# A change to a kernel

A Trainium2 kernel in raw Bass. Each change is traced through the code before it is run; then its result is given, and at the end why.

## The inputs

From the reference program:

~~~python
kernel_name = 'mk_audio_tower_d2_tok_audfeat768_r4_a696b9'
~~~

The reference program's inputs, by name, type and shape:

~~~text
x: float32 [64, 90, 750]
L0_tok_W: float32 [192, 1440]
L0_tok_b: float32 [192]
L0_attn_qkv_weight: float32 [576, 192]
L0_attn_qkv_bias: float32 [576]
L0_attn_proj_weight: float32 [192, 192]
L0_attn_proj_bias: float32 [192]
L0_ffn_gate_w: float32 [192, 4]
L0_ffn_gate_b: float32 [4]
L0_ffn_gate_center: float32 [4]
L0_ffn_w1: float32 [4, 192, 768]
L0_ffn_b1: float32 [4, 768]
L0_ffn_w2: float32 [4, 768, 192]
L0_ffn_b2: float32 [4, 192]
L1_attn_wq: float32 [192, 192]
L1_attn_bq: float32 [192]
L1_attn_wk: float32 [192, 192]
L1_attn_bk: float32 [192]
L1_attn_wv: float32 [192, 192]
L1_attn_bv: float32 [192]
L1_attn_w1: float32 [96, 12]
L1_attn_b1: float32 [96]
L1_attn_w2: float32 [12, 8]
L1_attn_b2: float32 [12]
L1_attn_w3: float32 [48, 1]
L1_attn_b3: float32 [48]
L1_attn_w4: float32 [12, 4]
L1_attn_b4: float32 [12]
L1_ffn_Wg: float32 [192, 8]
L1_ffn_bg: float32 [8]
L1_ffn_W1: float32 [8, 192, 768]
L1_ffn_b1: float32 [8, 768]
L1_ffn_W2: float32 [8, 768, 192]
L1_ffn_b2: float32 [8, 192]
~~~

## The kernel

This version passes the check below. Parts that the changes do not touch are left out, as marked.

~~~python
from contextlib import ExitStack
import concourse.bass as bass
from concourse import mybir
F32 = mybir.dt.float32
F32R = mybir.dt.float32r
I32 = mybir.dt.int32
U32 = mybir.dt.uint32
ALU = mybir.AluOpType
ACT = mybir.ActivationFunctionType
AX = mybir.AxisListType
B, CH, T_IN = 64, 90, 750
PATCH, N = 16, 46
C = 192
CA, CB = C // 2, C // 2
TOK = B * N
GB = 8
G = B // GB
GT = GB * N
H, HD = 12, 16
PAIRS = H // 2
PB = PAIRS // 2
NN = 2 * N
# ... lines 23 to 28 stand in the diff
RT = G * Q3
TILES0 = (TOK + 4 * 127) // 128
TILES1 = (2 * TOK + 8 * 127) // 128
def seg(block):
    return (slice(0, CA), CA) if block == 0 else (slice(CA, C), CB)
class Tower:
    def __init__(self, nc, inp, out):
        self.nc, self.inp, self.out = nc, inp, out
        self.used = []
    def semaphore(self, scope, name):
        handle = scope.enter_context(self.nc.semaphore(name))
        self.used.append(handle)
        return handle
    def clear_semaphores(self):
        with self.nc.Block() as block:
            @block.gpsimd
            def _(pool):
# ... lines 46 to 94 stand in the diff
        HB = GB // 2
        with ExitStack() as ctx:
            sb = lambda name, shape, dt=F32: ctx.enter_context(nc.sbuf_tensor(name, shape, dt))
            sem = lambda name: self.semaphore(ctx, name)
            w_nat = sb("tok_w", [96, 2, CH * PATCH])
            wT_high, wT_low = sb("tok_wT_high", [96, PATCH, C], F32R), sb("tok_wT_low", [96, PATCH, C], F32R)
            bias = sb("tok_bias", [128, 2])
            xs = [sb(f"x_half{a}", [96, HB, N * PATCH]) for a in range(2)]
            high = [sb(f"x_high{i}", [96, GB, N * PATCH], F32R) for i in range(2)]
            low = [sb(f"x_low{i}", [96, GB, N * PATCH], F32R) for i in range(2)]
            psT = [ctx.enter_context(nc.psum_tensor(f"tok_psT{i}", [128, 512], F32)) for i in range(2)]
            psY = [[ctx.enter_context(nc.psum_tensor(f"tok_y{i}{k}", [128, 512], F32)) for k in range(2)]
                   for i in range(2)]
            w_in, b_in = sem("tok_w_in"), sem("tok_b_in")
# ... lines 109 to 115 stand in the diff
            y_done = [sem(f"y_done{i}") for i in range(2)]
            y_kept_act = [sem(f"y_kept_act{i}") for i in range(2)]
            y_kept_dve = [sem(f"y_kept_dve{i}") for i in range(2)]
            block = ctx.enter_context(nc.Block())
            half = lambda a: slice(HB * a, HB * a + HB)
            @block.sync
            def _(sp):
                sp.dma_start(w_nat[:, :, :], inp["L0_tok_W"].rearrange("(h e) f -> e h f", h=2)).then_inc(w_in, 16)
                sp.dma_start(bias[0:CA, 0:1], inp["L0_tok_b"][0:CA].rearrange("(e a) -> e a", a=1)).then_inc(b_in, 16)
                sp.dma_start(bias[0:CB, 1:2], inp["L0_tok_b"][CA:C].rearrange("(e a) -> e a", a=1)).then_inc(b_in, 16)
                for a in range(2):
                    sp.wait_ge(padded, a + 1)
                    sp.dma_start(xs[a][0:CH, :, :], x_d[HB * a:HB * a + HB].rearrange("b c t -> c b t")).then_inc(x_in[a], 16)
                with sp.Fori(0, G - 1) as g:
                    for a in range(2):
                        sp.wait_ge(split_done[a], g + 1)
                        sp.dma_start(xs[a][0:CH, :, :], x_d[bass.ds((g + 1) * GB + HB * a, HB)].rearrange("b c t -> c b t"))\
# ... lines 133 to 142 stand in the diff
                        pe.wait_ge(wT_made, k - 1)
                    for j in range(4):
                        p, side = 2 * k + j // 2, j % 2
                        src = w_nat[:, side, :].rearrange("e (c p) -> e p c", p=PATCH)[:, p, :]
                        mm = pe.transpose(psT[k % 2][0:CH, 96 * j:96 * j + 96], src, self.ident[0:96, 0:96])
                    mm.then_inc(turned, 1)
                pe.wait_ge(wT_made, PATCH // 2)
                for s in range(2):
                    pe.sem_inc(y_done[s], 1)
                with pe.Fori(0, G // 2) as i:
                    for s in range(2):
# ... lines 154 to 157 left out
                        for n, (w, x) in enumerate(parts):
                            for k in range(2):
                                cols, rows = seg(k)
                                for p in range(PATCH):
                                    mm = pe.matmul(psY[s][k][0:rows, 0:GT], w[:, p, cols], x[:, :, p:N * PATCH:PATCH],
# ... lines 163 to 165 left out
                split(0, 0)
                with eng.Fori(0, G // 2 - 1) as i:
                    split(i, 1)
                    keep(i, 0)
                    split(i + 1, 0)
                    keep(i, 1)
                split(G // 2 - 1, 1)
                keep(G // 2 - 1, 0)
                keep(G // 2 - 1, 1)
# ... lines 175 to 180 stand in the diff
                dve.wait_ge(wT_padded, 2)
                for k in range(PATCH // 2):
                    dve.wait_ge(wT_high_made, k + 1)
                    dve.tensor_tensor(two_weights(wT_low, k), psT[k % 2][0:CH, 0:384], two_weights(wT_high, k).bitcast(F32),
                                      ALU.subtract).then_inc(wT_made, 1)
                dve.wait_ge(b_in, 32)
                for s in range(2):
                    dve.sem_inc(y_kept_dve[s], 1)
                def split(i, s):
                    for a in range(2):
                        dve.wait_ge(high_made[s], i * 2 + a + 1)
                        dve.tensor_tensor(low[s][:, half(a), :], xs[a][:, :, :], high[s][:, half(a), :].bitcast(F32),
# ... lines 193 to 195 left out
                def keep(i, s):
                    dve.wait_ge(y_done[s], i + 2)
                    dve.tensor_scalar(hT[1][0:CB, bass.ds((i * 2 + s) * GT, GT)], psY[s][1][0:CB, 0:GT],
                                      bias[0:CB, 1:2], None, ALU.add).then_inc(y_kept_dve[s], 1)
                over_groups(dve, split, keep)
            @block.scalar
            def _(act):
                act.wait_ge(wT_padded, 2)
                for k in range(PATCH // 2):
                    act.wait_ge(turned, k + 1)
                    act.activation(two_weights(wT_high, k), psT[k % 2][0:CH, 0:384], ACT.Copy).then_inc(wT_high_made, 1)
                act.wait_ge(b_in, 32)
                for s in range(2):
                    act.sem_inc(y_kept_act[s], 1)
                def split(i, s):
                    act.wait_ge(y_done[s], i + 1)
                    for a in range(2):
                        act.wait_ge(x_in[a], (i * 2 + s) * 16 + 16)
                        act.activation(high[s][:, half(a), :], xs[a][:, :, :], ACT.Copy).then_inc(high_made[s], 1)
                def keep(i, s):
                    act.wait_ge(y_done[s], i + 2)
                    act.activation(hT[0][:, bass.ds((i * 2 + s) * GT, GT)], psY[s][0][0:CA, 0:GT], ACT.Identity,
                                   bias=bias[0:CA, 0:1]).then_inc(y_kept_act[s], 1)
                over_groups(act, split, keep)
    def layernorm(self, name):
        nc, hT, xT = self.nc, self.hT, self.xT
        SLOTS = 4
        TC, TT = GT // 4, 4
        with ExitStack() as ctx:
            sb = lambda n, shape, dt=F32: ctx.enter_context(nc.sbuf_tensor(f"{name}_{n}", shape, dt))
            sem = lambda n: self.semaphore(ctx, f"{name}_{n}")
# ... lines 227 to 231 left out
            psM = [ctx.enter_context(nc.psum_tensor(f"{name}_mean{s}", [128, 512], F32)) for s in range(SLOTS)]
            psV = [ctx.enter_context(nc.psum_tensor(f"{name}_var{s}", [128, 512], F32)) for s in range(SLOTS)]
            zeroed, mean, centred, squared = sem("zeroed"), sem("mean"), sem("centred"), sem("squared")
            var, rooted, inverted, spread, normed = sem("var"), sem("rooted"), sem("inverted"), sem("spread"), sem("normed")
            block = ctx.enter_context(nc.Block())
# ... lines 237 to 239 left out
            def _(pe):
                pe.sem_inc(spread, SLOTS)
                pe.sem_inc(var, SLOTS)
                with pe.Fori(0, G // SLOTS) as i:
                    for s in range(SLOTS):
                        pe.wait_ge(centred, 2 * turn(i, s, 0) + 2)
                        for k in range(2):
                            mm = pe.matmul(psM[s][0:CA, 0:GT], self.mean_w[0:CA, 0:CA],
                                           hT[k][0:CA, bass.ds((i * SLOTS + s) * GT, GT)], start=(k == 0), stop=(k == 1))
                        mm.then_inc(mean, 1)
                    for s in range(SLOTS):
                        pe.wait_ge(squared, turn(i, s, 1) + 1)
                        pe.wait_ge(normed, 2 * turn(i, s, 0) + 2)
                        for t in range(TT):
                            for k in range(2):
                                mm = pe.matmul(psV[s][0:TC, GT + t:GT + t + 1], sq[s][:, k, TC * t:TC * t + TC],
                                               self.mean_w[0:CA, 0:1], start=(k == 0), stop=(k == 1))
                        mm.then_inc(var, 1)
                    for s in range(SLOTS):
                        pe.wait_ge(inverted, 2 * turn(i, s, 1) + 2)
                        pe.matmul(psV[s][0:CA, 0:GT], self.ones[0:96, 0:CA], diag[s][:, :, :], start=True, stop=True)\
                          .then_inc(spread, 1)
            @block.vector
            def _(dve):
# ... lines 264 to 267 left out
                with dve.Fori(0, G // SLOTS) as i:
# ... lines 269 to 275 left out
                    for s in range(SLOTS):
# ... lines 277 to 280 left out
                        dve.tensor_tensor(diag[s][0:TC, :, :],
                                          self.ident[0:TC, 0:TC].rearrange("p (a t) -> p a t", a=1).to_broadcast([TC, TT, TC]),
                                          inv[s][:, :].rearrange("p (t a) -> p t a", a=1).to_broadcast([TC, TT, TC]),
                                          ALU.mult).then_inc(inverted, 1)
                    for s in range(SLOTS):
                        dve.wait_ge(spread, turn(i, s, 1) + 1)
                        for k in range(2):
                            dve.tensor_tensor(xT[k][0:CA, bass.ds((i * SLOTS + s) * GT, GT)], cen[s][:, k, :],
                                              psV[s][0:CA, 0:GT], ALU.mult).then_inc(normed, 1)
            @block.gpsimd
            def _(pool):
                for s in range(SLOTS):
                    pool.memset(diag[s][64:96, :, :], 0.0).then_inc(zeroed, 1)
            @block.scalar
            def _(act):
                act.sem_inc(squared, SLOTS)
                act.sem_inc(rooted, SLOTS)
                with act.Fori(0, G // SLOTS) as i:
                    for s in range(SLOTS):
                        act.wait_ge(centred, 2 * turn(i, s, 1) + 2)
                        act.wait_ge(var, turn(i, s, 0) + 1)
                        act.activation(sq[s][:, :, :], cen[s][:, :, :], ACT.Square).then_inc(squared, 1)
                    for s in range(SLOTS):
                        act.wait_ge(var, turn(i, s, 1) + 1)
                        act.wait_ge(inverted, 2 * turn(i, s, 0) + 2)
                        act.activation(dev[s][:, :], psV[s][0:TC, GT:GT + TT], ACT.Sqrt, bias=self.eps[0:TC, 0:1])\
                           .then_inc(rooted, 1)
    def turn_blocks(self, pe, bank, src, cols):
        for j in range(len(src)):
            mm = pe.transpose(bank[0:CA, 96 * j:96 * j + 96], src[j], self.ident[0:96, 0:96])
        return mm
    def attention0(self):
        nc, inp, hT, xT = self.nc, self.inp, self.hT, self.xT
# ... lines 314 to 316 left out
        with ExitStack() as ctx:
            sb = lambda n, shape, dt=F32: ctx.enter_context(nc.sbuf_tensor(f"a0_{n}", shape, dt))
            ps = lambda n, shape: ctx.enter_context(nc.psum_tensor(f"a0_{n}", shape, F32))
            sem = lambda n: self.semaphore(ctx, f"a0_{n}")
# ... lines 321 to 325 left out
            pow2, above, below = sb("pow2", [96, 2]), sb("above", [96, 2]), sb("below", [96, 2])
# ... lines 327 to 329 left out
            qm = sb("q_masked", [96, 2, 3, GB, NN])
            v = sb("v", [96, GB, C])
            shifted = [sb(f"shifted{e}", [NN, 2, PAIRS, N]) for e in range(2)]
            top = [sb(f"top{e}", [NN, 2, PAIRS]) for e in range(2)]
            total = [sb(f"total{e}", [NN, 2, PAIRS]) for e in range(2)]
            inv_total = [sb(f"inv_total{e}", [NN, 2, PAIRS]) for e in range(2)]
            pT = [[sb(f"pT{k}{e}", [96, 3, NN]) for e in range(2)] for k in range(2)]
# ... lines 337 to 353 left out
            block = ctx.enter_context(nc.Block())
# ... lines 355 to 368 left out
            def _(sp):
                sp.dma_start(w_nat[:, 0:6, :], inp["L0_attn_qkv_weight"].rearrange("(r e) c -> e r c", e=96)).then_inc(w_in, 16)
                sp.dma_start(w_nat[:, 6:8, :], inp["L0_attn_proj_weight"].rearrange("(r e) c -> e r c", e=96)).then_inc(w_in, 16)
                sp.dma_start(wT[1][96:97, 0:3, :], inp["L0_attn_qkv_bias"].rearrange("(a r c) -> a r c", a=1, r=3)).then_inc(rows_in, 16)
                sp.dma_start(wT[1][96:97, 3, :], inp["L0_attn_proj_bias"].rearrange("(a c) -> a c", a=1)).then_inc(rows_in, 16)
            @block.gpsimd
            def _(pool):
# ... lines 376 to 386 left out
                for k in range(2):
                    pool.tensor_copy(xg[0:CA, k, :], xT[k][0:CA, 0:GT]).then_inc(xg_made, 1)
                for d in range(2):
                    pool.wait_ge(kept[d], place(-1, VJOB + d)[1] + 2)
                for k in range(2):
                    pool.tensor_copy(xg[0:CA, k, :], xT[k][0:CA, GT:2 * GT]).then_inc(xg_made, 1)
                with pool.Fori(0, G - 2) as i:
                    for d in range(2):
                        pool.wait_ge(kept[d], place(i, VJOB + d)[1] + 2)
                    for k in range(2):
                        pool.tensor_copy(xg[0:CA, k, :], xT[k][0:CA, bass.ds((i + 2) * GT, GT)]).then_inc(xg_made, 1)
            @block.tensor
            def _(pe):
# ... lines 400 to 413 left out
                def project(i, what):
                    s, before = place(i, QJOB + what)
                    pe.wait_ge(kept[s], before + 1)
                    for m in range(2):
                        for k in range(2):
                            r = CA + k
                            mm = pe.matmul(ring[s][0:CA, m, 0:GT], wT[k][0:r, what, CA * m:CA * m + CA],
                                           xT[k][0:r, bass.ds((i + 1) * GT, GT)], start=(k == 0), stop=(k == 1))
                    mm.then_inc(full[s], 1)
                def values(i):
                    pe.wait_ge(xg_made, i * 2 + 4)
                    for d in range(2):
                        s, before = place(i, VJOB + d)
                        pe.wait_ge(kept[s], before + 1)
                        for n in range(4):
                            b = 4 * d + n
                            for k in range(2):
                                r = CA + k
                                mm = pe.matmul(ring[s][0:N, n // 2, C * (n % 2):C * (n % 2) + C],
                                               xg[0:r, k, N * b:N * b + N], wT[k][0:r, 2, :],
                                               start=(k == 0), stop=(k == 1))
                        mm.then_inc(full[s], 1)
                def scores(i, bb):
                    s, before = score_place(i, bb)
                    pe.wait_ge(kept[s], before + 1)
                    for j in range(2):
                        b = 2 * bb + j
                        for pr in range(PAIRS):
                            mm = pe.matmul(ring[s][0:NN, j, N * pr:N * pr + N], qm[:, pr // 3, pr % 3, b, :],
                                           kT[:, pr // 3, N * b:N * b + N], start=True, stop=True)
# ... lines 444 to 500 left out
            def _(act):
# ... lines 502 to 510 left out
                def keep_queries(i):
                    s, before = place(i, QJOB)
                    act.wait_ge(full[s], before + 1)
                    act.activation(qT[:, :, :], ring[s][0:CA, :, 0:GT], ACT.Copy, scale=HD ** -0.5).then_inc(kept[s], 1)
                def keep_values(i):
                    for d in range(2):
                        s, before = place(i, VJOB + d)
                        act.wait_ge(full[s], before + 1)
                        act.activation(v[0:N, 4 * d:4 * d + 4, :].rearrange("n (j a) c -> n j (a c)", j=2),
                                       ring[s][0:N, :, 0:2 * C], ACT.Copy).then_inc(kept[s], 1)
# ... lines 521 to 550 left out
            def _(dve):
# ... lines 552 to 565 left out
                dve.scalar_tensor_tensor(out=expo[:, :], in0=lng[:, :], scalar=0.35, in1=expo[:, :], op0=ALU.mult,
                                         op1=ALU.add).then_inc(scale_step, 1)
# ... lines 568 to 575 left out
                dve.tensor_tensor(up[:, :], above[:, :], below[:, :], ALU.is_gt).then_inc(scale_step, 1)
# ... lines 577 to 603 left out
                def shift(i, bb):
# ... lines 605 to 609 left out
                    dve.tensor_reduce(top[e][:, :, :], src, AX.X, ALU.max).then_inc(soft[e], 1)
# ... lines 611 to 614 left out
                def normalise(i, bb):
                    e, n = bb % 2, (i * 2 + bb // 2) * 3
                    dve.wait_ge(raised[e], i * 2 + bb // 2 + 1)
                    dve.tensor_reduce(total[e][:, :, :], shifted[e][:, :, :, :], AX.X, ALU.add).then_inc(soft[e], 1)
# ... lines 619 to 624 left out
                def keep_outputs(i, d):
                    for k in range(2):
# ... lines 627 to 632 left out
                        dve.scalar_tensor_tensor(out=dst, in0=src[:, :, 1, :], scalar=self.half_mask[0:CA, 1:2],
                                                 in1=dst, op0=ALU.mult, op1=ALU.add).then_inc(o_kept, 1)
                def group(i, more):
# ... lines 636 to 648 left out
                    for m in range(2):
# ... lines 650 to 652 left out
                        dve.tensor_tensor(h_at, h_at, ring[s][0:CA, 0, 0:GT], ALU.add).then_inc(kept[s], 1)
# ... lines 654 to 660 left out
    def attention1(self):
        nc, inp, hT, xT = self.nc, self.inp, self.hT, self.xT
# ... lines 663 to 666 left out
        HB = H // 2
# ... lines 668 to 670 left out
        with ExitStack() as ctx:
            sb = lambda n, shape, dt=F32: ctx.enter_context(nc.sbuf_tensor(f"a1_{n}", shape, dt))
            ps = lambda n, shape: ctx.enter_context(nc.psum_tensor(f"a1_ps_{n}", shape, F32))
            sem = lambda n: self.semaphore(ctx, f"a1_{n}")
# ... lines 675 to 706 left out
            def _(pool):
                for s in range(2):
                    pool.sem_inc(kept[s], 1)
                for k in range(2):
                    pool.tensor_copy(xg[0:CA, k, :], xT[k][0:CA, 0:GT]).then_inc(xg_made, 1)
                with pool.Fori(0, G - 1) as i:
                    for s in range(2):
                        pool.wait_ge(kept[s], job_kept(i, VJOB + s))
                    for k in range(2):
                        pool.tensor_copy(xg[0:CA, k, :], xT[k][0:CA, bass.ds((i + 1) * GT, GT)]).then_inc(xg_made, 1)
# ... lines 717 to 819 left out
            def _(act):
# ... lines 821 to 832 left out
                def keep_values(i):
                    for d in range(2):
                        job = VJOB + d
                        act.wait_ge(full[job % 2], job_full(i, job))
                        act.activation(v[0:N, 4 * d:4 * d + 4, :].rearrange("n (j a) c -> n j (a c)", j=2),
                                       ring[job % 2][0:N, :, 0:2 * C], ACT.Copy).then_inc(kept[job % 2], 1)
# ... lines 839 to 844 left out
                def first_and_third(i):
                    for p in range(PAIRS):
                        act.wait_ge(mid_made, i * PAIRS + p + 1)
                        for bb in range(4):
                            job = AJOB + 4 * p + bb
                            act.wait_ge(full[job % 2], job_full(i, job))
                            act.activation(maps[p % 2][:, 2 * bb:2 * bb + 2, :, :].rearrange("m j o n -> m j (o n)"),
                                           ring[job % 2][0:NN, :, 0:O1 * N], ACT.Relu).then_inc(kept[job % 2], 1)
# ... lines 853 to 869 left out
            def _(dve):
# ... lines 871 to 883 left out
                def second(i, p):
# ... lines 885 to 888 left out
                    for o in range(O1):
                        n = (i * PAIRS + p) * (O1 - 1) + o
                        if o == 0:
                            ins = dve.tensor_scalar(mid[p % 2][:, :, :], m[:, :, 0, :], const(p, W2), const(p, B2), ALU.mult, ALU.add)
                        else:
                            dve.wait_ge(mid_step, n)
                            ins = dve.scalar_tensor_tensor(out=mid[p % 2][:, :, :], in0=m[:, :, o, :], scalar=const(p, W2 + o),
                                                           in1=mid[p % 2][:, :, :], op0=ALU.mult, op1=ALU.add)
                        ins.then_inc(mid_step if o < O1 - 1 else mid_made, 1)
                def fourth(i, p):
# ... lines 899 to 902 left out
                    for j in range(O3):
                        n = (i * PAIRS + p) * (O3 - 1) + j
                        if j == 0:
                            ins = dve.tensor_scalar(out, f[:, 0, :], const(p, W4), const(p, B4), ALU.mult, ALU.add)
                        else:
                            dve.wait_ge(amap_step, n)
                            ins = dve.scalar_tensor_tensor(out=out, in0=f[:, j, :], scalar=const(p, W4 + j), in1=out,
                                                           op0=ALU.mult, op1=ALU.add)
                        ins.then_inc(amap_step if j < O3 - 1 else amap_made, 1)
# ... lines 912 to 917 left out
                def keep_outputs(i, k):
                    for h in range(2):
# ... lines 920 to 922 left out
                        dve.scalar_tensor_tensor(out=dst, in0=src[:, :, 0, :], scalar=self.half_mask[0:CA, 0:1], in1=dst,
                                                 op0=ALU.mult, op1=ALU.add).then_inc(o_half, 1)
                        dve.wait_ge(o_half, i * 4 + 2 * k + h + 1)
                        dve.scalar_tensor_tensor(out=dst, in0=src[:, :, 1, :], scalar=self.half_mask[0:CA, 1:2], in1=dst,
                                                 op0=ALU.mult, op1=ALU.add).then_inc(o_kept, 1)
# ... lines 928 to 949 left out
    def attention1_weights(self, wT, kmixT, wide, kmix, qm, qT, xg, v, aT, ring, psT):
        nc, inp = self.nc, self.inp
        HB, KR = H // 2, 96 + H // 2
        NC = wide.shape[2]
        with ExitStack() as ctx:
            sb = lambda n, shape, dt=F32: ctx.enter_context(nc.sbuf_tensor(f"a1w_{n}", shape, dt))
            sem = lambda n: self.semaphore(ctx, f"a1w_{n}")
# ... lines 957 to 971 left out
            def _(sp):
                for a, n in enumerate(("q", "v")):
                    sp.dma_start(w_nat[:, 2 * a:2 * a + 2, :], inp[f"L1_attn_w{n}"].rearrange("(r e) c -> e r c", e=96)).then_inc(w_in, 16)
                    sp.dma_start(wT[1][96:97, a, :], inp[f"L1_attn_b{n}"].rearrange("(a c) -> a c", a=1)).then_inc(rows_in, 16)
                sp.dma_start(wk_nat[:, :, 0:C], inp["L1_attn_wk"].rearrange("(r e) c -> e r c", e=96)).then_inc(w_in, 16)
                with nc.allow_non_contiguous_dma(reason="one bias value for each row"):
                    sp.dma_start(wk_nat[:, :, C:C + 1], inp["L1_attn_bk"].rearrange("(r e a) -> e r a", e=96, a=1)).then_inc(w_in, 16)
                    sp.dma_start(w1_nat[:, :], inp["L1_attn_w1"]).then_inc(w_in, 16)
                    sp.dma_start(b1_rows[96:KR, :, :], inp["L1_attn_b1"].rearrange("(k h o) -> h k o", k=2, o=O1)).then_inc(b1_in, 16)
                    at = 0
                    for n, width in (("w2", 8), ("b2", 1), ("w3", 4), ("b3", 4), ("w4", 4), ("b4", 1)):
                        src = inp[f"L1_attn_{n}"]
                        if len(src.shape) == 2:
                            src = src.rearrange("a b -> (a b)")
                        sp.dma_start(conv[:, :, at:at + width], src.rearrange("(r s o) -> s r o", s=2, o=width)).then_inc(conv_in, 16)
                        at += width
            @block.gpsimd
            def _(pool):
                pool.memset(v[:, :, :], 0.0).then_inc(zeroed, 1)
                pool.memset(aT[:, :, :], 0.0).then_inc(zeroed, 1)
                pool.memset(xg[96:97, 1, :], 1.0).then_inc(zeroed, 1)
# ... lines 993 to 1023 left out
            def _(dve):
                dve.tensor_reduce(diag[:, :], self.ident[0:96, 0:96].rearrange("p (h d) -> p d h", d=HD), AX.X, ALU.add).then_inc(diag_made, 1)
# ... lines 1026 to 1034 left out
                dve.tensor_copy(wide[:, :, :].rearrange("m p c -> m (p c)"), ring[1][0:NN, 0, 0:PAIRS * NC]).then_inc(wide_made, 1)
                dve.wait_ge(spread_made, 1)
                dve.wait_ge(diag_made, 1)
                for k in range(2):
                    for o in range(O1):
                        ins = dve.tensor_tensor(mixer[:, k, o, :, :], spread[:, k, :, o:o + 1].to_broadcast([96, H, HD]),
                                                diag[:, :].rearrange("p (a d) -> p a d", a=1).to_broadcast([96, H, HD]), ALU.mult)
                        ins.then_inc(mixer_made, 1)
                dve.wait_ge(b1_in, 16)
                for k in range(2):
                    for b in range(GB):
                        dve.tensor_copy(kmix[96:KR, k, b, :, :],
                                        b1_rows[96:KR, k, :].rearrange("h (o n) -> h o n", n=1).to_broadcast([HB, O1, N])).then_inc(rows_made, 1)
# ... lines 1048 to 1055 left out
    def experts(self, name, gate, tiles, last):
        nc, inp, hT, xT = self.nc, self.inp, self.hT, self.xT
# ... lines 1058 to 1063 left out
        with ExitStack() as outer:
# ... lines 1065 to 1075 left out
            weights_in = self.semaphore(outer, f"{name}_weights_in")
# ... lines 1077 to 1082 left out
    def route(self, name, E, TOPK, tiles, gate_w, gate_b, centre, pos, weight, expert_of, h_rows, sorted_x, sorted_y, early, loads):
        nc, hT, xT = self.nc, self.hT, self.xT
        w1, w2, b2, w1_d, b1_d, w2_d, b2_d, weights_in = loads
        sources = [xT, hT] if h_rows is not None else [xT]
        S = len(sources)
        with ExitStack() as ctx:
            sb = lambda n, shape, dt=F32: ctx.enter_context(nc.sbuf_tensor(f"{name}_{n}", shape, dt))
            ps = lambda n, shape: ctx.enter_context(nc.psum_tensor(f"{name}_ps_{n}", shape, F32))
            sem = lambda n: self.semaphore(ctx, f"{name}_{n}")
# ... lines 1092 to 1117 left out
            psP, psC = ps("before", [128, 512]), ps("counts", [128, 512])
# ... lines 1119 to 1131 left out
            def _(sp):
                for k in range(2):
                    sp.dma_start(gw[k][0:CA, :], gate_w[CA * k:CA * k + CA, :]).then_inc(gate_in, 16)
                sp.dma_start(gw[1][CA:CA + 1, :], gate_b.rearrange("(a e) -> a e", a=1)).then_inc(gate_in, 16)
                if centre is not None:
                    sp.dma_start(centre_row[CA:CA + 1, :], centre.rearrange("(a e) -> a e", a=1)).then_inc(centre_in, 16)
                sp.dma_start(sorted_x.rearrange("(t p) c -> p t c", p=128),
                             self.zeros[:, :].rearrange("p (t c) -> p t c", t=1).to_broadcast([128, tiles, C])).then_inc(cleared, 16)
                for k in range(2):
                    sp.dma_start(w1[k][0:CA, :, :], w1_d[:, CA * k:CA * k + CA, :].rearrange("e c f -> c e f")).then_inc(weights_in, 16)
                sp.dma_start(w1[1][CA:CA + 1, :, :], b1_d.rearrange("(a e) f -> a e f", a=1)).then_inc(weights_in, 16)
                for e in range(E):
                    sp.dma_start(w2[:, e, :, :], w2_d[e].rearrange("(q p) c -> p q c", p=128)).then_inc(weights_in, 16)
                sp.dma_start(b2[:, :, :], b2_d.rearrange("(a e) c -> a e c", a=1)).then_inc(weights_in, 16)
                if TOPK == 2:
                    sp.dma_start(sorted_y.rearrange("(t p) c -> p t c", p=128),
                                 self.zeros[:, :].rearrange("p (t c) -> p t c", t=1).to_broadcast([128, tiles, C])).then_inc(y_cleared, 16)
                    sp.wait_ge(y_cleared, 16)
            @block.gpsimd
            def _(pool):
                pool.iota(e_int[:, :], pattern=[[1, E]], base=-100, channel_multiplier=0).then_inc(iota_made, 1)
                pool.iota(t_int[:, :], pattern=[[1, tiles]], base=0, channel_multiplier=0).then_inc(iota_made, 1)
# ... lines 1154 to 1172 left out
            def _(pe):
# ... lines 1174 to 1193 left out
                pe.matmul(psC[:, 0:RT * E], self.ones[:, :], chosen[:, :, :], start=True, stop=True).then_inc(counted, 1)
            @block.scalar
            def _(act):
                for s in range(2):
                    act.sem_inc(rows_kept[s], 1)
                with act.Fori(0, G // 2) as i:
                    for s in range(2):
                        for a in range(S):
                            if a == S - 1:
                                act.wait_ge(scored[s], i + 1)
                            else:
                                act.wait_ge(turned[s][a], i + 1)
                            act.activation(rows[a][:, bass.ds((i * 2 + s) * Q3, 2), :].rearrange("p q c -> p (q c)"),
                                           psR[bank(s, a)][:, 0, 0:2 * C], ACT.Copy)
                            act.activation(rows[a][0:ROWS[2], bass.ds((i * 2 + s) * Q3 + 2, 1), :].rearrange("p q c -> p (q c)"),
                                           psR[bank(s, a)][0:ROWS[2], 1, 0:C], ACT.Copy)\
                               .then_inc(rows_kept[bank(s, a)], 1)
                if TOPK == 2:
                    act.wait_ge(exp_needed, 1)
                    act.activation(weight[1][:, :], best[1][:, :], ACT.Exp).then_inc(exp_made, 1)
            @block.vector
            def _(dve):
                steps = 0
                def step(ins):
                    nonlocal steps
                    ins.then_inc(step_done, 1)
                    steps += 1
                    dve.wait_ge(step_done, steps)
# ... lines 1222 to 1239 left out
                def keep_scores(i, s):
# ... lines 1241 to 1243 left out
                    dve.tensor_copy(score[0:ROWS[2], bass.ds(j + 2, 1), :].rearrange("p q e -> p (q e)"),
                                    psS[s][0:ROWS[2], 2 * E:3 * E]).then_inc(score_kept[s], 1)
# ... lines 1246 to 1268 left out
                if TOPK == 2:
# ... lines 1270 to 1275 left out
                    dve.tensor_tensor(chosen[:, :, :], pick[0][:, :, :], pick[1][:, :, :], ALU.add).then_inc(picked, 1)
# ... lines 1277 to 1324 left out
                if TOPK == 2:
                    step(dve.tensor_copy(need_f[:, :], passed[:, :, 0]))
                    step(dve.tensor_scalar(load_need[:, :], need_f[:, :], 16.0 * RT, 16.0 * RT, ALU.mult, ALU.add))
                    for s in range(2):
                        step(dve.tensor_scalar(need_i[:, s:s + 1], end[:, E - 2:E - 1], float(1 - s), None, ALU.add))
                    step(dve.tensor_scalar(need_i[:, :], need_i[:, :], 1, None, ALU.logical_shift_right))
                    step(dve.tensor_copy(need_f[:, 0:2], need_i[:, :]))
                    step(dve.tensor_scalar(gather_need[:, :], need_f[:, 0:2], 16.0, 16.0, ALU.mult, ALU.add))
    def run_experts(self, name, E, tiles, func, w1, w2, b2, expert_of, weights_in, sorted_x, sorted_y, pos, early):
# ... lines 1334 to 1336 left out
        with ExitStack() as ctx:
            sb = lambda n, shape, dt=F32: ctx.enter_context(nc.sbuf_tensor(f"{name}_{n}", shape, dt))
            ps = lambda n, shape: ctx.enter_context(nc.psum_tensor(f"{name}_ps_{n}", shape, F32))
            sem = lambda n: self.semaphore(ctx, f"{name}_{n}")
# ... lines 1341 to 1360 left out
            block = ctx.enter_context(nc.Block())
# ... lines 1362 to 1396 left out
            def _(pool):
# ... lines 1398 to 1401 left out
                for j in range(RT):
                    r = ROWS[j % Q3]
# ... lines 1404 to 1408 left out
                for s in range(2):
                    pool.wait_ge(y_out[s], needs[s])
                    pool.tensor_tensor(wait_mark[:, s, :], self.zeros[:, 0:8], self.zeros[:, 0:8], ALU.add)
                for j in range(RT):
                    r = ROWS[j % Q3]
                    pool.indirect_dma_start(out=x_rows[0:r, j, :], out_offset=None, in_=sorted_y,
                                            in_offset=bass.IndirectOffsetOnAxis(ap=pos[0][0:r, j:j + 1], axis=0))\
                        .then_inc(self.gather_ready[name][j // Q3], 16)
            @block.tensor
            def _(pe):
                def turn_x(n, s):
                    pe.wait_ge(x_in[s], n * 16 + 16)
                    for k in range(2):
                        mm = pe.transpose(psX[0:CA, s, 128 * k:128 * k + 128], x_in_buf[s][:, CA * k:CA * k + CA], self.ident[:, :])
# ... lines 1423 to 1435 left out
                def turn_hidden(n, s):
                    pe.wait_ge(h_kept[s], n + 1)
                    for q in range(FC):
                        mm = pe.transpose(psT[:, q // 3, 128 * (q % 3):128 * (q % 3) + 128], hid[s][:, 128 * q:128 * q + 128],
                                          self.ident[:, :])
                    mm.then_inc(t_done[s], 1)
                def second_product(n, s):
# ... lines 1443 to 1449 left out
                    pe.matmul(psY[:, s, 0:C], self.ones[0:1, 0:128], b2[:, :, :].rearrange("a e c -> a (e c)")[:, bass.ds(e * C, C)],
# ... lines 1451 to 1470 left out
            def _(act):
                def step(n, s):
                    act.wait_ge(h_done[s], n + 1)
                    act.activation(hid[s][:, :].rearrange("p (a f) -> p a f", a=2), psH[s][:, :, 0:F // 2], func).then_inc(h_kept[s], 1)
                over_tiles(act, 0, step, tiles // 2, tiles)
# ... lines 1476 to 1500 left out
    def gather(self, name, TOPK, pos, weight, h_rows, got_lower, sorted_y):
        nc, hT = self.nc, self.hT
        with ExitStack() as ctx:
            sb = lambda n, shape, dt=F32: ctx.enter_context(nc.sbuf_tensor(f"{name}_{n}", shape, dt))
            sem = lambda n: self.semaphore(ctx, f"{name}_{n}")
            got = ([] if got_lower is None else [got_lower]) + [sb("got", [128, RT, C])]
            psG = [ctx.enter_context(nc.psum_tensor(f"{name}_back{s}", [128, 512], F32)) for s in range(2)]
# ... lines 1508 to 1511 left out
            block = ctx.enter_context(nc.Block())
            per_group = 16 * Q3 * TOPK
            @block.gpsimd
            def _(pool):
                for j in range(RT):
                    for t in range(TOPK - 1, TOPK):
                        r = ROWS[j % Q3]
                        pool.indirect_dma_start(out=got[t][0:r, j, :], out_offset=None, in_=sorted_y,
                                                in_offset=bass.IndirectOffsetOnAxis(ap=pos[t][0:r, j:j + 1], axis=0))\
                            .then_inc(ready[j // Q3], 16)
            if h_rows is None:
                @block.tensor
                def _(pe):
                    for j in range(RT):
                        s, r = j % 2, ROWS[j % Q3]
                        if j % Q3 == 0:
                            pe.wait_ge(ready[j // Q3], per_group)
                        if j >= 2:
                            pe.wait_ge(added[s], 2 * (j // 2))
                        for k in range(2):
                            mm = pe.transpose(psG[s][0:CA, 128 * k:128 * k + r], got[0][0:r, j, CA * k:CA * k + CA],
                                              self.ident[0:r, 0:r])
                        mm.then_inc(back[s], 1)
                @block.vector
                def _(dve):
                    for j in range(RT):
                        s, r = j % 2, ROWS[j % Q3]
                        at = GT * (j // Q3) + 128 * (j % Q3)
                        dve.wait_ge(back[s], j // 2 + 1)
                        for k in range(2):
                            dve.tensor_tensor(hT[k][0:CA, at:at + r], hT[k][0:CA, at:at + r], psG[s][0:CA, 128 * k:128 * k + r],
                                              ALU.add).then_inc(added[s], 1)
            else:
                @block.vector
                def _(dve):
                    for j in range(RT):
                        r = ROWS[j % Q3]
                        if j % Q3 == 0:
                            dve.wait_ge(ready[j // Q3], per_group)
                        dve.scalar_tensor_tensor(out=got[0][0:r, j, :], in0=got[0][0:r, j, :], scalar=weight[0][0:r, j:j + 1],
                                                 in1=h_rows[0:r, j, :], op0=ALU.mult, op1=ALU.add).then_inc(mixed, 1)
                        if j >= 1:
                            finish = j - 1
                            rf = ROWS[finish % Q3]
                            dve.wait_ge(mixed, finish + 1)
                            dve.scalar_tensor_tensor(out=got[1][0:rf, finish, :], in0=got[1][0:rf, finish, :],
                                                     scalar=weight[1][0:rf, finish:finish + 1],
                                                     in1=got[0][0:rf, finish, :], op0=ALU.mult, op1=ALU.add).then_inc(summed, 1)
                    dve.wait_ge(mixed, RT)
                    dve.scalar_tensor_tensor(out=got[1][0:ROWS[2], RT - 1, :], in0=got[1][0:ROWS[2], RT - 1, :],
                                             scalar=weight[1][0:ROWS[2], RT - 1:RT],
                                             in1=got[0][0:ROWS[2], RT - 1, :], op0=ALU.mult, op1=ALU.add).then_inc(summed, 1)
                @block.sync
                def _(sp):
                    rows = self.out.rearrange("b n c -> (b n) c")
                    for g in range(G):
                        sp.wait_ge(summed, Q3 * (g + 1))
                        full = rows[GT * g:GT * g + 256, :].rearrange("(q p) c -> p q c", p=128)
                        sp.dma_start(full, got[1][:, Q3 * g:Q3 * g + 2, :]).then_inc(stored, 16)
                        sp.dma_start(rows[GT * g + 256:GT * g + GT, :], got[1][0:ROWS[2], Q3 * g + 2, :]).then_inc(stored, 16)
                    sp.wait_ge(stored, 32 * G)
def build(nc, inp, out):
    with ExitStack() as ctx:
        t = Tower(nc, inp, out)
        sb = lambda name, shape, dt=F32: ctx.enter_context(nc.sbuf_tensor(name, shape, dt))
        t.scattered, t.gather_ready = {}, {}
        for name in ("ffn0", "ffn1"):
            t.scattered[name] = ctx.enter_context(nc.semaphore(f"{name}_scattered"))
            t.gather_ready[name] = [ctx.enter_context(nc.semaphore(f"{name}_ready{g}")) for g in range(G)]
        t.hT = [sb("hT0", [CA, TOK]), sb("hT1", [CB, TOK])]
        t.xT = [sb("xT0", [CA, TOK]), sb("xT1", [CB + 1, TOK])]
        t.ident = sb("ident", [128, 128])
        t.head_mask = sb("head_mask", [128, 8])
        t.half_mask = sb("half_mask", [128, 2])
        t.pair_rows = sb("pair_rows", [2, NN])
        t.ones = sb("ones", [128, 128])
        t.mean_w = sb("mean_w", [128, 128])
        t.below = sb("below", [128, 128])
# ... lines 1590 to 1596 stand in the diff
        t.layernorm("norm2")
        t.experts("ffn0", ["L0_ffn_gate_w", "L0_ffn_gate_b", "L0_ffn_gate_center", "L0_ffn_w1", "L0_ffn_b1", "L0_ffn_w2",
                           "L0_ffn_b2"], TILES0, last=False)
        t.layernorm("norm3")
        t.clear_semaphores()
        t.attention1()
        t.layernorm("norm4")
        t.experts("ffn1", ["L1_ffn_Wg", "L1_ffn_bg", None, "L1_ffn_W1", "L1_ffn_b1", "L1_ffn_W2", "L1_ffn_b2"],
                  TILES1, last=True)
_INS = ['x', 'L0_tok_W', 'L0_tok_b', 'L0_attn_qkv_weight', 'L0_attn_qkv_bias', 'L0_attn_proj_weight',
# ... lines 1607 to 1610 left out
def kernel(**inputs):
# ... lines 1612 to 1617 left out
    for name in _INS:
        a = _np.ascontiguousarray(inputs[name])
        arrays[f"in_{name}"] = a
        inp[name] = nc.dram_tensor(f"in_{name}", a.shape, _mybir.dt.from_np(a.dtype), kind="ExternalInput").ap()
    out = nc.dram_tensor("out_0", (B, N, C), F32, kind="ExternalOutput").ap()
# ... lines 1623 to 1625 left out
~~~

## The check

Each version is built for the chip and then run in the instruction-level simulator with its race detector on. The run must end, and the outputs must be finite and agree with the reference within bounds. A version can fail by a data race, a semaphore race, a deadlock, NaN or inf, wrong values, a read of memory that it has not written, or a refusal by the build. The simulator fills memory that was never written with NaN and refuses most reads of bytes that still belong to an earlier tile.

## Change 1, to the kernel above

~~~diff
--- before.py
+++ after.py
@@ -23,6 +23,7 @@
 F = 768
 FC = F // 128
 EPS = 1e-5
+CONSTANTS = 17
 O1, O3 = 8, 4
 Q3 = 3
 ROWS = [128, 128, GT - 256]
@@ -46,49 +47,40 @@
                 for handle in self.used:
                     pool.sem_clear(handle)
         self.used = []
-    def constants(self):
-        nc = self.nc
-        with ExitStack() as ctx:
-            made = self.semaphore(ctx, "const_made")
-            block = ctx.enter_context(nc.Block())
-            ident, head, pairsel = self.ident, self.head_mask, self.pair_rows
-            @block.gpsimd
-            def _(pool):
-                steps = 0
-                def after(ins):
-                    nonlocal steps
-                    ins.then_inc(made, 1)
-                    steps += 1
-                    pool.wait_ge(made, steps)
-                after(pool.memset(ident[:, :], 0.0))
-                after(pool.affine_select(out=ident[:, :], in_=ident[:, :], compare_op=ALU.not_equal, fill=1.0,
-                                         base=0, pattern=[[-1, 128]], channel_multiplier=1))
-                after(pool.memset(head[:, :], 1.0))
-                after(pool.affine_select(out=head[:, :], in_=head[:, :], compare_op=ALU.is_ge, fill=0.0,
-                                         base=0, pattern=[[-HD, 8]], channel_multiplier=1))
-                after(pool.affine_select(out=head[:, :], in_=head[:, :], compare_op=ALU.is_ge, fill=0.0,
-                                         base=HD - 1, pattern=[[HD, 8]], channel_multiplier=-1))
-                after(pool.memset(pairsel[:, :], 1.0))
-                after(pool.affine_select(out=pairsel[:, :], in_=pairsel[:, :], compare_op=ALU.is_ge, fill=0.0,
-                                         base=0, pattern=[[1, NN]], channel_multiplier=-N))
-                after(pool.affine_select(out=pairsel[:, :], in_=pairsel[:, :], compare_op=ALU.is_ge, fill=0.0,
-                                         base=N - 1, pattern=[[-1, NN]], channel_multiplier=N))
-                after(pool.memset(self.ones[:, :], 1.0))
-                after(pool.memset(self.mean_w[:, :], 1.0 / C))
-                after(pool.memset(self.below[:, :], 1.0))
-                after(pool.affine_select(out=self.below[:, :], in_=self.below[:, :], compare_op=ALU.is_gt, fill=0.0,
-                                         base=0, pattern=[[1, 128]], channel_multiplier=-1))
-                after(pool.memset(self.xT[1][CB:CB + 1, :], 1.0))
-                after(pool.memset(self.zeros[:, :], 0.0))
-                after(pool.memset(self.eps[:, :], EPS))
-                after(pool.memset(self.row_valid[:, :, :], 1.0))
-                after(pool.affine_select(out=self.row_valid[:, :, Q3 - 1:Q3], in_=self.row_valid[:, :, Q3 - 1:Q3],
-                                         compare_op=ALU.is_ge, fill=0.0, base=ROWS[2] - 1,
-                                         pattern=[[0, G], [0, 1]], channel_multiplier=-1))
-            @block.vector
-            def _(dve):
-                dve.wait_ge(made, 5)
-                dve.tensor_reduce(self.half_mask[:, :], head[:, :].rearrange("p (r s) -> p s r", s=2), AX.X, ALU.add)
+    def write_constants(self, pool, made):
+        ident, head, pairsel = self.ident, self.head_mask, self.pair_rows
+        steps = 0
+        def after(ins):
+            nonlocal steps
+            ins.then_inc(made, 1)
+            steps += 1
+            pool.wait_ge(made, steps)
+        after(pool.memset(ident[:, :], 0.0))
+        after(pool.affine_select(out=ident[:, :], in_=ident[:, :], compare_op=ALU.not_equal, fill=1.0,
+                                 base=0, pattern=[[-1, 128]], channel_multiplier=1))
+        after(pool.memset(head[:, :], 1.0))
+        after(pool.affine_select(out=head[:, :], in_=head[:, :], compare_op=ALU.is_ge, fill=0.0,
+                                 base=0, pattern=[[-HD, 8]], channel_multiplier=1))
+        after(pool.affine_select(out=head[:, :], in_=head[:, :], compare_op=ALU.is_ge, fill=0.0,
+                                 base=HD - 1, pattern=[[HD, 8]], channel_multiplier=-1))
+        after(pool.memset(pairsel[:, :], 1.0))
+        after(pool.affine_select(out=pairsel[:, :], in_=pairsel[:, :], compare_op=ALU.is_ge, fill=0.0,
+                                 base=0, pattern=[[1, NN]], channel_multiplier=-N))
+        after(pool.affine_select(out=pairsel[:, :], in_=pairsel[:, :], compare_op=ALU.is_ge, fill=0.0,
+                                 base=N - 1, pattern=[[-1, NN]], channel_multiplier=N))
+        after(pool.memset(self.ones[:, :], 1.0))
+        after(pool.memset(self.mean_w[:, :], 1.0 / C))
+        after(pool.memset(self.below[:, :], 1.0))
+        after(pool.affine_select(out=self.below[:, :], in_=self.below[:, :], compare_op=ALU.is_gt, fill=0.0,
+                                 base=0, pattern=[[1, 128]], channel_multiplier=-1))
+        after(pool.memset(self.xT[1][CB:CB + 1, :], 1.0))
+        after(pool.memset(self.zeros[:, :], 0.0))
+        after(pool.memset(self.eps[:, :], EPS))
+        after(pool.memset(self.row_valid[:, :, :], 1.0))
+        after(pool.affine_select(out=self.row_valid[:, :, Q3 - 1:Q3], in_=self.row_valid[:, :, Q3 - 1:Q3],
+                                 compare_op=ALU.is_ge, fill=0.0, base=ROWS[2] - 1,
+                                 pattern=[[0, G], [0, 1]], channel_multiplier=-1))
+        assert steps == CONSTANTS
     def embed(self):
         nc, inp, hT = self.nc, self.inp, self.hT
         x_d = inp["x"][:, :, 0:N * PATCH]
@@ -109,7 +101,7 @@
             x_in = [sem(f"x_in{a}") for a in range(2)]
             turned, wT_high_made, wT_made = sem("tok_turned"), sem("tok_wT_high_made"), sem("tok_wT_made")
             wT_padded = sem("tok_wT_padded")
-            padded = sem("tok_padded")
+            padded, const_made = sem("tok_padded"), sem("const_made")
             high_made = [sem(f"x_high_made{i}") for i in range(2)]
             low_made = [sem(f"x_low_made{i}") for i in range(2)]
             split_done = [sem(f"x_split{a}") for a in range(2)]
@@ -133,10 +125,10 @@
                           .then_inc(x_in[a], 16)
             @block.gpsimd
             def _(pool):
-                pool.memset(xs[0][64:96, :, :], 0.0).then_inc(padded, 1)
-                pool.memset(xs[1][64:96, :, :], 0.0).then_inc(padded, 1)
+                self.write_constants(pool, const_made)
             @block.tensor
             def _(pe):
+                pe.wait_ge(const_made, 2)
                 pe.wait_ge(w_in, 16)
                 for k in range(PATCH // 2):
                     if k >= 2:
@@ -175,6 +167,11 @@
             two_weights = lambda w, k: w[0:CH, 2 * k:2 * k + 2, :].rearrange("c p e -> c (p e)")
             @block.vector
             def _(dve):
+                for a in range(2):
+                    dve.memset(xs[a][64:96, :, :], 0.0).then_inc(padded, 1)
+                dve.wait_ge(const_made, 5)
+                dve.tensor_reduce(self.half_mask[:, :], self.head_mask[:, :].rearrange("p (r s) -> p s r", s=2), AX.X, ALU.add)
+                dve.wait_ge(const_made, CONSTANTS)
                 for w in (wT_high, wT_low):
                     dve.tensor_copy(w[64:96, :, :], self.zeros[64:96, :].rearrange("c (a e) -> c a e", a=1).to_broadcast([32, PATCH, C]))\
                        .then_inc(wT_padded, 1)
@@ -1590,7 +1587,6 @@
         t.zeros = sb("zeros", [128, C])
         t.eps = sb("eps", [128, 1])
         t.row_valid = sb("row_valid", [128, G, Q3])
-        t.constants()
         t.embed()
         t.layernorm("norm1")
         t.attention0()
~~~

### Trace

1. The diff, in order.
 - Hunk 1 adds the module constant `CONSTANTS = 17`.
 - Hunk 2 replaces `constants()`, which had its own semaphore `const_made` and its own Block, with `write_constants(self, pool, made)`. The pool instructions are the same, an assert closes them, and the `@block.vector` part leaves.
 - Hunk 3 adds `const_made` to the semaphores of `embed`.
 - Hunk 4 makes the Pool body of `embed` a call of `write_constants`. The two Pool memsets of `xs[a][64:96]` go, and PE gains `pe.wait_ge(const_made, 2)`.
 - Hunk 5 gives DVE the two memsets with `padded`, a wait for 5, the reduce into `half_mask`, and a wait for `CONSTANTS`.
 - Hunk 6 drops `t.constants()` from `build`.

2. Count of the assert. The `after` calls are: ident memset 1, select 2; head memset 3, selects 4 and 5; pairsel memset 6, selects 7 and 8; ones 9; mean_w 10; below memset 11, select 12; xT row 13; zeros 14; eps 15; row_valid memset 16, select 17. `steps` ends at 17, so `assert steps == CONSTANTS` holds and every wait for 17 can be met.

3. Which thresholds cover which bytes? PE reads `self.ident[0:96, 0:96]` in its transposes. The last write of ident is step 2, and PE waits for 2. DVE reads `self.head_mask` after waiting for 5, and the last write of head is step 5. DVE reads `self.zeros[64:96, :]` after waiting for 17, while zeros is written at step 14. No constant is rewritten after the count that its reader awaits.

4. Can one of those counts be reached by another increment? Only Pool increments `const_made`. Each instruction increments by 1, and `pool.wait_ge(made, steps)` follows before the next issues. Value 2 therefore means steps 1 and 2, and value 5 means steps 1 to 5. The Trainium skill's GPSIMD page warns that consecutive Pool instructions do not order the Q7 cores against each other; here the wait after each step is on the completion semaphore, so memset then in-place select on ident, head, pairsel, below and row_valid is ordered. There is no clear of `const_made` inside `embed`.

5. The padding of `xs` moved from Pool to DVE. `dve.memset(xs[a][64:96, :, :], 0.0).then_inc(padded, 1)` runs for a = 0 and then a = 1. SP waits `padded >= a + 1` and then writes `xs[a][0:CH]`, that is partitions 0 to 89. The overlap is partitions 64 to 89.
 - For a = 0 SP needs 1, which is the first memset's completion. For a = 1 it needs 2, which is both.
 - Could the second memset complete first and supply the 1? The Trainium skill states that the VectorE queue is strict FIFO, and that a next op not held may start before an earlier one's pipe is empty, in one in-order datapath. Both memsets, 32 partitions by 4 x 736 floats, go through that one in-order datapath, so the second cannot finish ahead. The suspicion does not survive.

6. Who reads partitions 90 to 95 of `xs`? ACT reads `xs[a][:, :, :]` after `x_in[a] >= 16`. That DMA was issued by SP after its wait on `padded`, so the memset precedes ACT's read. DVE's `split` reads `xs[a]` after `high_made[s]`, behind ACT. In later trips, g = 3 for instance, SP rewrites partitions 0 to 89 only, after `split_done[a] >= 4`; the pad rows stay zero to the last group.

7. Legality of the moved instruction: a DVE memset of fp32 in SBUF starting at partition 64 over 32 partitions. VectorE may write SBUF, and the start lies on a quadrant. The reduce is the former one with `self.head_mask` for the alias `head`: source viewed as [128, 2, 4], output [128, 2]. Both are sound operands.

8. The reduce carries no increment. Is `half_mask` needed before an ordering point? Its printed readers are `keep_outputs` in both attention phases, on DVE, after the Block of `embed` and the Block of norm1 close. Behind it on DVE come many instructions whose increments other engines await. Within `embed` no printed line touches `half_mask`. Nothing reads it early.

9. The Block boundary between constants and embed is gone, so each engine of `embed` is checked for a constant read without a wait.
 - SP: DMAs `w_nat`, `bias` and `xs`, with no constant.
 - ACT: `ACT.Copy` on psT and xs, and `ACT.Identity` with `bias=bias[0:CA, 0:1]`, which comes from a DMA behind `b_in >= 32`. No eps is used.
 - PE: ident in the transposes, covered in step 3; then the matmuls take `w` and `x` from parts. Lines 154 to 157 and 163 to 165 are left out and lie outside the hunks.
 - DVE: zeros and head_mask, both covered. Its later work reads psT, wT, xs, high, psY and bias.

10. The weight pads. DVE copies zeros into `wT_high[64:96]` and `wT_low[64:96]`, each incrementing `wT_padded`. Both ACT and DVE wait for 2 before writing rows 0 to 89. The order is intact: the copies wait for all 17 steps.

11. Is there a cycle? Pool waits only on itself. DVE's memsets wait on nothing, then DVE waits on Pool. SP waits on DVE's first two instructions. PE waits on Pool step 2 and on `w_in`. PE's k = 0 and k = 1 transposes fill the two psT buffers and then need `wT_made >= 1`, which needs DVE after step 17 and ACT after `wT_padded = 2`. ACT needs `turned`. Each arrow points to something that finishes.

12. Later phases read ones, mean_w, eps, xT row 96, below, row_valid and pair_rows. Pool's last wait, for 17, comes before it leaves the Block of `embed`, so all are written when norm1 starts. Pool's write of `xT[1][96:97]` meets no access to xT in `embed`; DVE and ACT write hT there.

13. Names and space: all the constant tensors are allocated in `build` before `t.embed()`. No SBUF or PSUM tensor is added. `const_made` now lives beside embed's semaphores, about thirty plus the eighteen outer ones. It is still appended to `self.used` for the clear.

14. Weighing: no fault was found. The riskiest new access is DVE's read of `self.zeros[64:96, :]` with no Block boundary before it, closed by `dve.wait_ge(const_made, CONSTANTS)`. Next is PE's ident read, closed by `pe.wait_ge(const_made, 2)`. The forecast is that the version runs to the end with the same values.

Verdict before the run: it passes the check (chance of passing: 95 in 100).

### Result

The version passed the check.

## Why change 1 passed

A near version failed with a data race:

~~~text
RaceCondition: Serialization hazard (Pool instruction with Q7 core 0 writing SBUF partitions 64-79 then Pool instruction with Q7 core 4 writing SBUF partitions 64-79): the earlier instruction is Pool instruction #6 and engine Pool is only synchronized with Pool instructions through #4 when the current instruction issues; two Q7 cores both reading, or both writing, the same 16 SBUF partitions at the same time can corrupt data and hang the Pool engine (seen on trn2 hardware). Make the Pool engine wait for the earlier instruction's completion before it issues the current one.
Earlier instruction:
[cut]
~~~

From that version to this one:

~~~diff
--- before.py
+++ after.py
@@ -126,6 +126,4 @@
             @block.gpsimd
             def _(pool):
-                pool.memset(xs[0][64:96, :, :], 0.0).then_inc(padded, 1)
-                pool.memset(xs[1][64:96, :, :], 0.0).then_inc(padded, 1)
                 self.write_constants(pool, const_made)
             @block.tensor
@@ -170,4 +168,6 @@
             @block.vector
             def _(dve):
+                for a in range(2):
+                    dve.memset(xs[a][64:96, :, :], 0.0).then_inc(padded, 1)
                 dve.wait_ge(const_made, 5)
                 dve.tensor_reduce(self.half_mask[:, :], self.head_mask[:, :].rearrange("p (r s) -> p s r", s=2), AX.X, ALU.add)
~~~

The weakest place is Pool's instruction order once `write_constants` shares `embed`'s block with the padding. The message gives the rule: two Q7 cores may not both write the same 16 partitions unless Pool has waited for the earlier instruction. Cores are counted from the operand's start partition. A memset of `xs[a][64:96, :, :]` uses core 0 for partitions 64-79; the memset of `ident[:, :]` uses core 4 for them.

The near version issued two such `xs` memsets, which increment `padded`, a semaphore on which Pool never waits. `after(pool.memset(ident[:, :], 0.0))` came next. The pair is likely an `xs` memset and that one; the message names cores and partitions, not buffers.

Here `dve.memset(xs[a][64:96, :, :], 0.0)` does the padding, so no `xs` memset stands on Pool. The other changes of start, such as `xT[1][CB:CB + 1, :]` at 96, lie between calls of `after`, whose `pool.wait_ge(made, steps)` waits on each completion.

Before the change, the same two Pool memsets came after a separate constants block in which every Pool instruction was waited for. They shared one start, hence one core map, and no Pool instruction followed them in `embed`. SP still waits `padded` at `a + 1` before loading.

On a chip. No chip run of this version is shown, and a pass in the simulator leaves that open.

The trace in hindsight. The forecast was right. Step 4 decided it: the wait after every `after` call orders Pool's instructions. It did not note that the core map moves with the start partition, and step 5 did not see that moving the padding to DVE removes such a clash; step 14 ranked the `self.zeros` read as riskiest instead.

Step 13, "about thirty": `embed` makes 22 semaphores. Step 8, "no printed line touches `half_mask`": the added `dve.tensor_reduce` writes it there; only a reader is absent.

Step 9 left PE's operands partly to left-out lines. The pass settles in the simulator the `padded` order, the early PE start and the missing block boundary.

To carry over. When Pool instructions from separate blocks are merged into one, check each pair whose operands start at different partitions, not only neighbours: without a Pool wait on the earlier completion or an explicit drain, different Q7 cores may write the same 16 partitions.
